# Folding and transposing the projected strip: PE transposes into the spare half of t_ps, halves summed on the vector engine, turn kept for the adjacency groups

A Trainium2 kernel in raw Bass, reviewed for correctness before it was run.

## The reference

~~~python
import numpy as np
import jax
import jax.numpy as jnp
def _softmax(x, axis=-1):
    return jax.nn.softmax(x, axis=axis)
def _gelu(x):
    return jax.nn.gelu(x, approximate=True)
def _silu(x):
    return jax.nn.silu(x)
def _sigmoid(x):
    return jax.nn.sigmoid(x)
def _layernorm(x, axis=-1, eps=1e-05):
    m = jnp.mean(x, axis=axis, keepdims=True)
    v = jnp.var(x, axis=axis, keepdims=True)
    return (x - m) / jnp.sqrt(v + eps)
def _scatter_add(tgt, idx, src, axis=0):
    return tgt.at[idx].add(src)
def _segment_sum(src, seg, n):
    return jax.ops.segment_sum(src, seg, n)
kernel_name = 'mk_adj_preln_d1_adj_r2_5b83a6'
def setup_inputs(seed: int=0):
    np.random.seed(seed)
    _w = jnp.asarray
    def _rec_inputs():
        import jax
        import jax.numpy as jnp
        _gk = jax.random.key(seed)
        x = 0.0001732 + 1 * jax.random.normal(jax.random.fold_in(_gk, 1), (5120, 64), jnp.float32)
        _a = jax.random.bernoulli(jax.random.fold_in(_gk, 2), 0.000390625, (5120, 5120))
        _af = _a.astype(jnp.float32)
        _af = _af * jax.random.uniform(jax.random.fold_in(_gk, 3), (5120, 5120), jnp.float32, 0.05, 0.02)
        adj = _af
        return (x, adj)
    x, adj = _rec_inputs()
    def _L0_gnn_setup():
        import jax, jax.numpy as jnp
        import numpy as np
        N_USERS = 2048
        N_ITEMS = 3072
        EMB = 64
        LN_EPS = 1e-05
        key = jax.random.key(seed)
        ks = jax.random.split(key, 10)
        N = N_USERS + N_ITEMS
        ego = jax.random.normal(ks[0], (N, EMB), jnp.float32)
        adj = (jax.random.uniform(ks[1], (N, N), jnp.float32) < 0.01).astype(jnp.float32) * 0.02
        xav = float(np.sqrt(6.0 / (EMB + EMB)))
        W_u = jax.random.uniform(ks[2], (EMB, EMB), jnp.float32, -xav, xav)
        W_i = jax.random.uniform(ks[3], (EMB, EMB), jnp.float32, -xav, xav)
        diag_u = jax.random.uniform(ks[4], (N_USERS,), jnp.float32, 0.99, 1.01)
        diag_i = jax.random.uniform(ks[5], (N_ITEMS,), jnp.float32, 0.99, 1.01)
        par_u = jax.random.uniform(ks[6], (2,), jnp.float32, 0.0, 0.99)
        par_i = jax.random.uniform(ks[7], (2,), jnp.float32, 0.0, 0.99)
        ln_gamma = jnp.ones((EMB,), jnp.float32)
        ln_beta = jnp.zeros((EMB,), jnp.float32)
        return {'ego_embeddings': ego, 'adj': adj, 'W_u': W_u, 'diag_u': diag_u, 'par_u': par_u, 'W_i': W_i, 'diag_i': diag_i, 'par_i': par_i, 'ln_gamma': ln_gamma, 'ln_beta': ln_beta}
    _L0_gnn_all = _L0_gnn_setup()
    _L0_gnn_in = {k: v for k, v in _L0_gnn_all.items() if k in ('W_u', 'diag_u', 'par_u', 'W_i', 'diag_i', 'par_i', 'ln_gamma', 'ln_beta')}
    del _L0_gnn_all
    return {'x': x, 'adj': adj, 'L0_gnn_W_u': _L0_gnn_in['W_u'], 'L0_gnn_diag_u': _L0_gnn_in['diag_u'], 'L0_gnn_par_u': _L0_gnn_in['par_u'], 'L0_gnn_W_i': _L0_gnn_in['W_i'], 'L0_gnn_diag_i': _L0_gnn_in['diag_i'], 'L0_gnn_par_i': _L0_gnn_in['par_i'], 'L0_gnn_ln_gamma': _L0_gnn_in['ln_gamma'], 'L0_gnn_ln_beta': _L0_gnn_in['ln_beta']}
def reference(x, adj, L0_gnn_W_u, L0_gnn_diag_u, L0_gnn_par_u, L0_gnn_W_i, L0_gnn_diag_i, L0_gnn_par_i, L0_gnn_ln_gamma, L0_gnn_ln_beta):
    import jax
    import jax.numpy as jnp
    def _L0_gnn_ref(ego_embeddings, adj, W_u, diag_u, par_u, W_i, diag_i, par_i, ln_gamma, ln_beta):
        import jax, jax.numpy as jnp
        import numpy as np
        N_USERS = 2048
        N_ITEMS = 3072
        EMB = 64
        LN_EPS = 1e-05
        nu = diag_u.shape[0]
        res = ego_embeddings
        ego_u = ego_embeddings[:nu]
        ego_i = ego_embeddings[nu:]
        u = par_u[0] * par_u[1] * (diag_u[:, None] * ego_u @ W_u) + ego_u
        i = par_i[0] * par_i[1] * (diag_i[:, None] * ego_i @ W_i) + ego_i
        e = jnp.concatenate([u, i], axis=0)
        h = adj @ (adj.T @ e)
        mu = jnp.mean(h, axis=-1, keepdims=True)
        var = jnp.var(h, axis=-1, keepdims=True)
        out = (h - mu) * jax.lax.rsqrt(var + LN_EPS) * ln_gamma + ln_beta + res
        return out
    h = jnp.maximum(_layernorm(x, axis=-1), 0.0)
    x = x + _L0_gnn_ref(h, adj, L0_gnn_W_u, L0_gnn_diag_u, L0_gnn_par_u, L0_gnn_W_i, L0_gnn_diag_i, L0_gnn_par_i, L0_gnn_ln_gamma, L0_gnn_ln_beta)
    return x
_drawn_inputs = setup_inputs
def setup_inputs(seed=0):
    import zlib
    import numpy as np
    out = dict(_drawn_inputs(seed))
    spreads = {'L0_gnn_ln_gamma': (1.0, 0.2), 'L0_gnn_ln_beta': (0.0, 0.1)}
    factors = {'L0_gnn_diag_u': 8.0, 'L0_gnn_W_i': 4.257, 'L0_gnn_diag_i': 8.0}
    for name, (base, spread) in spreads.items():
        noise = np.random.default_rng([zlib.crc32(name.encode()), seed]).standard_normal(out[name].shape)
        drawn = base * np.exp(spread * noise) if base else spread * noise
        out[name] = jnp.asarray(drawn.astype(out[name].dtype))
    for name, factor in factors.items():
        out[name] = (out[name] * factor).astype(out[name].dtype)
    return out
~~~

## The kernel before

This version passed the check below.

~~~python
import numpy as np
import concourse.bass as bass
from concourse import mybir
from contextlib import ExitStack
FP32 = mybir.dt.float32
ALU = mybir.AluOpType
ACT = mybir.ActivationFunctionType
AX = mybir.AxisListType
P = 128
N = 5120
D = 64
USERS = 2048
EPS = 1e-5
TILES = N // P
USER_TILES = USERS // P
ITEM_TILES = TILES - USER_TILES
CHUNK = 8
CHUNKS = TILES // CHUNK
W = 256
KB = W // P
STRIPS = N // W
PAIRS = STRIPS // 2
HALF = CHUNK // 2 * P
TURN = 16
Q = 32
QUADS = P // Q
PE_CHUNK = 0
BATCH = 2
BATCHES = (CHUNKS - 1) // BATCH
BATCH_COLS = BATCH * CHUNK * P
COPIES = [(u, a) for a in range(QUADS) for u in range(QUADS)]
POOL_COPIES, ACT_COPIES, DVE_COPIES = COPIES[0:2], COPIES[2:9], COPIES[9:16]
GROUP = 512 // P
GROUPS = CHUNK * KB // GROUP
USES = 1 + GROUPS
assert USES % 2 == 1
def gnn_kernel(nc, x, adj, w_u, diag_u, par_u, w_i, diag_i, par_i, gamma, beta, out, resid_dram):
    def rows_of(t, c):
        lo, hi = c * CHUNK, (c + 1) * CHUNK
        if hi <= USER_TILES:
            return t[0:USERS, :].rearrange("(p r) m -> p r m", r=USER_TILES)[:, lo:hi, :]
        lo, hi = lo - USER_TILES, hi - USER_TILES
        return t[USERS:N, :].rearrange("(p r) m -> p r m", r=ITEM_TILES)[:, lo:hi, :]
    adj_rows = [rows_of(adj, c) for c in range(CHUNKS)]
    x_rows = [rows_of(x, c) for c in range(CHUNKS)]
    out_rows = [rows_of(out, c) for c in range(CHUNKS)]
    resid_rows = [rows_of(resid_dram, c) for c in range(CHUNKS)]
    ctx = ExitStack()
    with ctx:
        def sb(name, shape):
            return ctx.enter_context(nc.sbuf_tensor(name, shape, FP32))
        def sem(name):
            return ctx.enter_context(nc.semaphore(name))
        a_in = sb("a_in", [P, 2 * CHUNKS, CHUNK, W])
        at_pe = sb("at_pe", [P, 2, KB, CHUNK * P])
        at_batch = sb("at_batch", [P, 2, BATCHES, KB, BATCH_COLS])
        moved = sb("moved", [P, BATCHES, KB * BATCH_COLS])
        e_sb = sb("e_sb", [P, TILES, D])
        tT_sb = sb("tT_sb", [P, W])
        t_sb = sb("t_sb", [P, KB, D])
        ident = sb("ident", [P, P])
        fold = sb("fold", [P, D])
        center = sb("center", [P, P])
        gamma_sb = sb("gamma_sb", [P, D])
        eps_sb = sb("eps_sb", [P, 1])
        zero_sb = sb("zero_sb", [P, 1])
        first = at_batch[:, 1, :, :, :].rearrange("p g k n -> p (g k n)")
        first_e = e_sb[:, :, :].rearrange("p r d -> p (r d)")
        last_ = a_in[:, 0:CHUNKS, :, :].rearrange("p s r m -> p (s r m)")
        def cut(base, at, *shape):
            n = int(np.prod(shape))
            v = base[:, at:at + n]
            if len(shape) == 2:
                v = v.rearrange("p (a b) -> p a b", b=shape[1])
            return v
        at = 0
        resid = cut(first, at, TILES, D); at += TILES * D
        h_sb = cut(first, at, TILES, D); at += TILES * D
        hT_sb = cut(first, at, 2, 512); at += 2 * 512
        sq0 = cut(first_e, 0, CHUNKS, 512)
        w2_u = cut(first, at, P); at += P
        w2_i = cut(first, at, P); at += P
        diag_sb = cut(first, at, TILES); at += TILES
        par_sb = cut(first, at, 4); at += 4
        par2_sb = cut(first, at, 2); at += 2
        beta_sb = cut(first, at, D); at += D
        sum0 = cut(first, at, TILES); at += TILES
        var0 = cut(first, at, TILES); at += TILES
        std0 = cut(first, at, TILES); at += TILES
        assert at <= BATCHES * KB * BATCH_COLS
        at = 0
        yT = cut(last_, at, CHUNKS, 512); at += CHUNKS * 512
        sq1 = cut(moved[:, 0, :], 0, CHUNKS, 512)
        y_sb = cut(last_, at, TILES, D); at += TILES * D
        var1 = cut(last_, at, CHUNKS, CHUNK); at += TILES
        std1 = cut(last_, at, CHUNKS, CHUNK); at += TILES
        resid1 = cut(last_, at, TILES, D); at += TILES * D
        assert at <= CHUNKS * CHUNK * W
        acc = ctx.enter_context(nc.psum_tensor("acc", [P, CHUNKS, 512], FP32))
        t_ps = ctx.enter_context(nc.psum_tensor("t_ps", [P, 512], FP32))
        turn = ctx.enter_context(nc.psum_tensor("turn", [P, 2, 512], FP32))
        x_landed = [sem(f"x_landed{c}") for c in range(CHUNKS)]
        small_landed = sem("small_landed")
        a_landed = [sem(f"a_landed{s}") for s in range(2 * CHUNKS)]
        consts_made = sem("consts_made")
        w2_zeroed = sem("w2_zeroed")
        pool_order = sem("pool_order")
        dve_order = sem("dve_order")
        act_order = sem("act_order")
        centered0 = sem("centered0")
        squared0 = sem("squared0")
        var0_made = sem("var0_made")
        std0_made = sem("std0_made")
        h_made = sem("h_made")
        h_transposed = sem("h_transposed")
        hT_copied = sem("hT_copied")
        hw_made = sem("hw_made")
        e_made = sem("e_made")
        resid_made = sem("resid_made")
        resid_parked = sem("resid_parked")
        resid_landed = [sem(f"resid_landed{c}") for c in range(CHUNKS)]
        projected = [[sem(f"projected{b}_{c}") for c in range(CHUNKS)] for b in range(2)]
        batch_moved = [[sem(f"batch_moved{b}_{g}") for g in range(BATCHES)] for b in range(2)]
        transposed = [[sem(f"transposed{b}_{g}") for g in range(BATCHES)] for b in range(2)]
        tT_copied = sem("tT_copied")
        turn_filled = sem("turn_filled")
        turn_emptied = sem("turn_emptied")
        applied = [sem(f"applied{b}") for b in range(2)]
        acc_final = sem("acc_final")
        yT_copied = sem("yT_copied")
        y_centered = sem("y_centered")
        squared1 = sem("squared1")
        var1_made = sem("var1_made")
        std1_made = sem("std1_made")
        y_scaled = sem("y_scaled")
        y_made = sem("y_made")
        out_stored = sem("out_stored")
        def quadrant_copy(b, g, u, a):
            slot = b * CHUNKS + 1 + g * BATCH
            src = a_in[u * Q:(u + 1) * Q, slot:slot + BATCH, :, :].rearrange(
                "p c r (k g i) -> p k (c r) g i", k=KB, g=QUADS)
            dst = moved[a * Q:(a + 1) * Q, g, :].rearrange("p (k r g i) -> p k r g i", k=KB, g=QUADS, i=Q)
            return dst[:, :, :, u, :], src[:, :, :, a, :]
        def wait_batch(engine, i, b, g, peeled):
            if not (peeled and b == 0):
                engine.wait_ge(transposed[1 - b][g], (i + b) * TURN)
            for c in range(1 + g * BATCH, 1 + (g + 1) * BATCH):
                engine.wait_ge(a_landed[b * CHUNKS + c], (i + 1) * TURN)
        with nc.Block() as block:
            @block.sync
            def _(sp):
                for c in range(CHUNKS):
                    sp.dma_start(resid[:, c * CHUNK:(c + 1) * CHUNK, :], x_rows[c]).then_inc(x_landed[c], 16)
                def load(b, c, column):
                    slot = b * CHUNKS + c
                    sp.dma_start(a_in[:, slot, :, :], adj_rows[c][:, :, bass.ds(column, W)])\
                        .then_inc(a_landed[slot], 16)
                for b in range(2):
                    for c in range(CHUNKS):
                        load(b, c, b * W)
                for c in range(CHUNKS):
                    sp.wait_ge(resid_made, c + 1)
                    sp.dma_start(resid_rows[c], resid[:, c * CHUNK:(c + 1) * CHUNK, :]).then_inc(resid_parked, 16)
                with sp.Fori(1, PAIRS) as i:
                    for b in range(2):
                        for c in range(CHUNKS):
                            if c != PE_CHUNK:
                                sp.wait_ge(batch_moved[b][(c - 1) // BATCH], i * TURN)
                            sp.wait_ge(projected[b][c], i * TURN)
                            load(b, c, (i * 2 + b) * W)
                sp.wait_ge(acc_final, 1)
                for c in range(CHUNKS):
                    sp.dma_start(resid1[:, c * CHUNK:(c + 1) * CHUNK, :], resid_rows[c]).then_inc(resid_landed[c], 16)
                for c in range(CHUNKS):
                    sp.wait_ge(y_made, c + 1)
                    sp.dma_start(out_rows[c], y_sb[:, c * CHUNK:(c + 1) * CHUNK, :]).then_inc(out_stored, 16)
                sp.wait_ge(out_stored, 16 * CHUNKS)
            @block.gpsimd
            def _(pool):
                g = nc.gpsimd
                g.memset(ident[:, :], 0.0).then_inc(pool_order, 1)
                g.memset(fold[:, :], 0.0).then_inc(pool_order, 1)
                g.memset(center[:, :], 0.0).then_inc(pool_order, 1)
                g.memset(w2_u, 0.0).then_inc(w2_zeroed, 1)
                g.memset(w2_i, 0.0).then_inc(w2_zeroed, 1)
                g.memset(eps_sb[:, :], EPS).then_inc(consts_made, 1)
                g.memset(zero_sb[:, :], 0.0).then_inc(pool_order, 1)
                pool.wait_ge(pool_order, 4)
                g.memset(center[0:D, 0:D], -1.0 / D).then_inc(pool_order, 1)
                g.memset(center[D:P, D:P], -1.0 / D).then_inc(pool_order, 1)
                pool.wait_ge(pool_order, 6)
                g.affine_select(out=ident[:, :], in_=ident[:, :], compare_op=ALU.not_equal, fill=1.0,
                                base=0, pattern=[[-1, P]], channel_multiplier=1).then_inc(consts_made, 1)
                g.affine_select(out=fold[:, :], in_=fold[:, :], compare_op=ALU.not_equal, fill=1.0,
                                base=0, pattern=[[-1, D]], channel_multiplier=1).then_inc(pool_order, 1)
                pool.wait_ge(pool_order, 7)
                g.affine_select(out=fold[:, :], in_=fold[:, :], compare_op=ALU.not_equal, fill=1.0,
                                base=-D, pattern=[[-1, D]], channel_multiplier=1).then_inc(consts_made, 1)
                g.affine_select(out=center[:, :], in_=center[:, :], compare_op=ALU.not_equal, fill=1.0 - 1.0 / D,
                                base=0, pattern=[[-1, P]], channel_multiplier=1).then_inc(consts_made, 1)
                def move_pair(i, peeled):
                    for b in range(2):
                        for g in range(BATCHES):
                            wait_batch(pool, i, b, g, peeled)
                            for n, (u, a) in enumerate(POOL_COPIES):
                                dst, src = quadrant_copy(b, g, u, a)
                                if n == 0:
                                    zero = zero_sb[u * Q:(u + 1) * Q, :].unsqueeze(2).unsqueeze(3).to_broadcast(
                                        [Q, KB, BATCH * CHUNK, Q])
                                    nc.gpsimd.tensor_tensor(dst, src, zero, ALU.subtract)\
                                        .then_inc(batch_moved[b][g], 1)
                                else:
                                    nc.gpsimd.tensor_copy(dst, src).then_inc(batch_moved[b][g], 1)
                for c in range(CHUNKS):
                    r = resid[:, c * CHUNK:(c + 1) * CHUNK, :]
                    pool.wait_ge(h_made, c + 1)
                    nc.gpsimd.tensor_tensor(r, r, h_sb[:, c * CHUNK:(c + 1) * CHUNK, :], ALU.add).then_inc(pool_order, 1)
                pool.wait_ge(small_landed, 16 * 10)
                for c in range(CHUNKS):
                    r = resid[:, c * CHUNK:(c + 1) * CHUNK, :]
                    pool.wait_ge(pool_order, 8 + c)
                    nc.gpsimd.tensor_tensor(r, r, beta_sb.unsqueeze(1).to_broadcast([P, CHUNK, D]), ALU.add)\
                        .then_inc(resid_made, 1)
                pool.wait_ge(consts_made, 4)
                pool.wait_ge(resid_made, CHUNKS)
                move_pair(0, True)
                with pool.Fori(1, PAIRS) as i:
                    move_pair(i, False)
                for g in range(BATCHES):
                    pool.wait_ge(batch_moved[1][g], PAIRS * TURN)
                for c in range(CHUNKS):
                    y = y_sb[:, c * CHUNK:(c + 1) * CHUNK, :]
                    pool.wait_ge(resid_landed[c], 16)
                    pool.wait_ge(y_scaled, c + 1)
                    nc.gpsimd.tensor_tensor(y, y, resid1[:, c * CHUNK:(c + 1) * CHUNK, :], ALU.add).then_inc(y_made, 1)
            @block.scalar
            def _(act):
                s = nc.scalar
                act.dma_start(diag_sb[:, 0:USER_TILES], diag_u.rearrange("(p r) -> p r", p=P)).then_inc(small_landed, 16)
                act.dma_start(diag_sb[:, USER_TILES:TILES], diag_i.rearrange("(p r) -> p r", p=P)).then_inc(small_landed, 16)
                act.dma_start(par_sb[:, 0:2], par_u.unsqueeze(0).to_broadcast([P, 2])).then_inc(small_landed, 16)
                act.dma_start(par_sb[:, 2:4], par_i.unsqueeze(0).to_broadcast([P, 2])).then_inc(small_landed, 16)
                act.dma_start(gamma_sb[:, :], gamma.unsqueeze(0).to_broadcast([P, D])).then_inc(small_landed, 16)
                act.dma_start(beta_sb, beta.unsqueeze(0).to_broadcast([P, D])).then_inc(small_landed, 16)
                act.wait_ge(w2_zeroed, 2)
                act.dma_start(w2_u[0:D, 0:D], w_u).then_inc(small_landed, 16)
                act.dma_start(w2_u[D:P, D:P], w_u).then_inc(small_landed, 16)
                act.dma_start(w2_i[0:D, 0:D], w_i).then_inc(small_landed, 16)
                act.dma_start(w2_i[D:P, D:P], w_i).then_inc(small_landed, 16)
                act.wait_ge(consts_made, 4)
                for c in range(CHUNKS):
                    act.wait_ge(centered0, c + 1)
                    s.activation(sq0[:, c, :], h_sb[:, c * CHUNK:(c + 1) * CHUNK, :].rearrange("p r d -> p (r d)"),
                                 ACT.Square).then_inc(squared0, 1)
                for c in range(CHUNKS):
                    act.wait_ge(var0_made, c + 1)
                    s.activation(std0[:, c * CHUNK:(c + 1) * CHUNK], var0[:, c * CHUNK:(c + 1) * CHUNK],
                                 ACT.Sqrt, scale=1.0 / D, bias=eps_sb[:, 0:1]).then_inc(std0_made, 1)
                for c in range(CHUNKS):
                    act.wait_ge(h_transposed, c + 1)
                    if c >= 2:
                        act.wait_ge(hw_made, c - 1)
                    s.copy(hT_sb[:, c % 2, :], turn[:, 0, :]).then_inc(hT_copied, 1)
                def take_t(st):
                    act.wait_ge(turn_filled, st * USES)
                    s.copy(t_sb[:, :, :].rearrange("p k d -> p (k d)"), turn[:, 0, 0:KB * D]).then_inc(turn_emptied, 1)
                def pair(i, peeled):
                    for b in range(2):
                        st = i * 2 + b
                        if not (peeled and b == 0):
                            take_t(st)
                        for n in range(GROUPS):
                            act.wait_ge(turn_filled, st * USES + 1 + n)
                            s.copy(at_pe[:, b, :, :].rearrange("p k n -> p (k n)")[:, n * 512:(n + 1) * 512],
                                   turn[:, (1 + n) % 2, :]).then_inc(turn_emptied, 1)
                        for g in range(BATCHES):
                            wait_batch(act, i, b, g, peeled)
                            for u, a in ACT_COPIES:
                                dst, src = quadrant_copy(b, g, u, a)
                                s.copy(dst, src).then_inc(batch_moved[b][g], 1)
                pair(0, True)
                with act.Fori(1, PAIRS) as i:
                    pair(i, False)
                take_t(STRIPS)
                def copy_yT(c):
                    act.wait_ge(acc_final, c + 1)
                    s.copy(yT[:, c, :], acc[:, c, :]).then_inc(yT_copied, 1)
                copy_yT(0)
                copy_yT(1)
                for c in range(CHUNKS):
                    act.wait_ge(y_centered, c + 1)
                    s.activation(sq1[:, c, :], acc[:, c, :], ACT.Square).then_inc(squared1, 1)
                    if c + 2 < CHUNKS:
                        copy_yT(c + 2)
                    act.wait_ge(var1_made, c + 1)
                    s.activation(std1[:, c, :], var1[:, c, :], ACT.Sqrt, scale=1.0 / D,
                                 bias=eps_sb[:, 0:1]).then_inc(std1_made, 1)
            @block.vector
            def _(dve):
                v = nc.vector
                done = [0]
                def ordered(ins):
                    done[0] += 1
                    ins.then_inc(dve_order, 1)
                    dve.wait_ge(dve_order, done[0])
                def tiles(t, c):
                    return t[:, c * CHUNK:(c + 1) * CHUNK, :]
                def per_tile(t, c):
                    return t[:, c * CHUNK:(c + 1) * CHUNK].unsqueeze(2).to_broadcast([P, CHUNK, D])
                for c in range(CHUNKS):
                    dve.wait_ge(x_landed[c], 16)
                    sums = sum0[:, c * CHUNK:(c + 1) * CHUNK]
                    ordered(v.reduce_sum(sums, tiles(resid, c), AX.X))
                    ordered(v.tensor_scalar(sums, sums, 1.0 / D, None, ALU.mult))
                    v.tensor_tensor(tiles(h_sb, c), tiles(resid, c), per_tile(sum0, c), ALU.subtract)\
                        .then_inc(centered0, 1)
                for c in range(CHUNKS):
                    dve.wait_ge(squared0, c + 1)
                    v.reduce_sum(var0[:, c * CHUNK:(c + 1) * CHUNK],
                                 sq0[:, c, :].rearrange("p (r d) -> p r d", d=D), AX.X).then_inc(var0_made, 1)
                dve.wait_ge(small_landed, 16 * 10)
                for j, (lo, hi) in enumerate(((0, USER_TILES), (USER_TILES, TILES))):
                    ordered(v.tensor_tensor(par2_sb[:, j:j + 1], par_sb[:, 2 * j:2 * j + 1],
                                            par_sb[:, 2 * j + 1:2 * j + 2], ALU.mult))
                    ordered(v.tensor_scalar(diag_sb[:, lo:hi], diag_sb[:, lo:hi], par2_sb[:, j:j + 1], None, ALU.mult))
                for c in range(CHUNKS):
                    dve.wait_ge(std0_made, c + 1)
                    r = std0[:, c * CHUNK:(c + 1) * CHUNK]
                    ordered(v.reciprocal(r, r))
                    v.scalar_tensor_tensor(out=tiles(h_sb, c), in0=tiles(h_sb, c), scalar=0.0,
                                           in1=per_tile(std0, c), op0=ALU.max, op1=ALU.mult).then_inc(h_made, 1)
                for c in range(CHUNKS):
                    dve.wait_ge(hw_made, c + 1)
                    ordered(v.tensor_tensor(tiles(e_sb, c), acc[:, c, :].rearrange("p (r d) -> p r d", d=D),
                                            per_tile(diag_sb, c), ALU.mult))
                    v.tensor_tensor(tiles(e_sb, c), tiles(e_sb, c), tiles(h_sb, c), ALU.add).then_inc(e_made, 1)
                def copy_batch(i, b, g, peeled=False):
                    wait_batch(dve, i, b, g, peeled)
                    for u, a in DVE_COPIES:
                        dst, src = quadrant_copy(b, g, u, a)
                        v.tensor_copy(dst, src).then_inc(batch_moved[b][g], 1)
                def transpose_batch(i, b, g):
                    dve.wait_ge(batch_moved[b][g], (i + 1) * TURN)
                    v.transpose(at_batch[:, b, g, :, :].rearrange("p k n -> p (k n)"), moved[:, g, :])\
                        .then_inc(transposed[b][g], TURN)
                def pair(i, peeled):
                    for b in range(2):
                        copy_batch(i, b, 0, peeled)
                        if peeled and b == 1:
                            dve.wait_ge(resid_parked, 16 * CHUNKS)
                        if not (peeled and b == 0):
                            transpose_batch(i + b - 1, 1 - b, 1)
                        copy_batch(i, b, 1, peeled)
                        dve.wait_ge(projected[b][CHUNKS - 1], (i + 1) * TURN)
                        v.tensor_copy(tT_sb[:, :], t_ps[:, 0:W]).then_inc(tT_copied, 1)
                        if not peeled:
                            dve.wait_ge(applied[b], i * TURN)
                        transpose_batch(i, b, 0)
                pair(0, True)
                with dve.Fori(1, PAIRS) as i:
                    pair(i, False)
                transpose_batch(PAIRS - 1, 1, 1)
                def by_half(t, c):
                    return tiles(t, c).rearrange("p (h r) d -> p r h d", h=2)
                for c in range(CHUNKS):
                    dve.wait_ge(squared1, c + 1)
                    v.reduce_sum(var1[:, c, :], sq1[:, c, :].rearrange("p (r d) -> p r d", d=D), AX.X)\
                        .then_inc(var1_made, 1)
                    dve.wait_ge(std1_made, c + 1)
                    ordered(v.reciprocal(std1[:, c, :], std1[:, c, :]))
                    rstd = std1[:, c, :].unsqueeze(2).to_broadcast([P, CHUNK, D])
                    ys = sq1[:, c, :].rearrange("p (r d) -> p r d", d=D)
                    ordered(v.tensor_tensor(ys, acc[:, c, :].rearrange("p (r d) -> p r d", d=D), rstd, ALU.mult))
                    v.tensor_tensor(by_half(y_sb, c), ys.rearrange("p (r h) d -> p r h d", h=2),
                                    gamma_sb[:, :].unsqueeze(1).unsqueeze(1).to_broadcast([P, CHUNK // 2, 2, D]),
                                    ALU.mult).then_inc(y_scaled, 1)
            @block.tensor
            def _(pe):
                t = nc.tensor
                pe.wait_ge(consts_made, 4)
                pe.wait_ge(small_landed, 16 * 10)
                for c in range(CHUNKS):
                    pe.wait_ge(h_made, c + 1)
                    if c:
                        pe.wait_ge(hT_copied, c)
                    for j in range(CHUNK // 2):
                        pairs = h_sb[:, c * CHUNK + 2 * j:c * CHUNK + 2 * j + 2, :].rearrange("p r d -> p (r d)")
                        ins = t.transpose(turn[:, 0, j * P:(j + 1) * P], pairs, ident[:, :])
                    ins.then_inc(h_transposed, 1)
                    pe.wait_ge(hT_copied, c + 1)
                    w2 = w2_u if c * CHUNK < USER_TILES else w2_i
                    for j in range(CHUNK // 2):
                        ins = t.matmul(acc[:, c, j * P:(j + 1) * P], hT_sb[:, c % 2, j * P:(j + 1) * P], w2,
                                       start=True, stop=True)
                    ins.then_inc(hw_made, 1)
                def fill_turn(st, slot, n, first_strip):
                    use = 1 + n
                    if use >= 2 and not (first_strip and use == 2):
                        pe.wait_ge(turn_emptied, st * USES + use - 2)
                    for j in range(GROUP):
                        r, k = (n * GROUP + j) % CHUNK, (n * GROUP + j) // CHUNK
                        ins = t.transpose(turn[:, use % 2, j * P:(j + 1) * P],
                                          a_in[:, slot, r, k * P:(k + 1) * P], ident[:, :])
                    ins.then_inc(turn_filled, 1)
                def project(st, i, b, first_strip=False):
                    for c in range(CHUNKS):
                        slot = b * CHUNKS + c
                        pe.wait_ge(a_landed[slot], (i + 1) * TURN)
                        if first_strip:
                            pe.wait_ge(e_made, c + 1)
                        for r in range(CHUNK):
                            if c == PE_CHUNK and r % 2 == 0:
                                fill_turn(st, slot, r // 2, first_strip)
                            o = (r % 2) * D
                            ins = t.matmul(t_ps[o:o + D, 0:W], e_sb[:, c * CHUNK + r, :], a_in[:, slot, r, :],
                                           start=(c == 0 and r < 2), stop=(c == CHUNKS - 1 and r >= CHUNK - 2))
                        ins.then_inc(projected[b][c], TURN)
                def turn_t(st):
                    pe.wait_ge(tT_copied, st + 1)
                    pe.wait_ge(turn_emptied, (st + 1) * USES - 1)
                    for k in range(KB):
                        ins = t.matmul(turn[:, 0, k * D:(k + 1) * D], tT_sb[:, k * P:(k + 1) * P], fold[:, :],
                                       start=True, stop=True)
                    ins.then_inc(turn_filled, 1)
                def apply(st, i, b, begin=False, end=False):
                    pe.wait_ge(turn_emptied, (st + 1) * USES)
                    for c in range(CHUNKS):
                        g, n = divmod(c - 1, BATCH)
                        if c != PE_CHUNK and n == 0:
                            pe.wait_ge(transposed[b][g], (i + 1) * TURN)
                        for k in range(KB):
                            for hf in range(2):
                                if c == PE_CHUNK:
                                    rows = at_pe[:, b, k, hf * HALF:(hf + 1) * HALF]
                                else:
                                    o = n * CHUNK * P + hf * HALF
                                    rows = at_batch[:, b, g, k, o:o + HALF]
                                ins = t.matmul(acc[hf * D:(hf + 1) * D, c, :], t_sb[:, k, :], rows,
                                               start=(begin and k == 0), stop=(end and k == KB - 1))
                        if end:
                            ins.then_inc(acc_final, 1)
                    if not end:
                        ins.then_inc(applied[b], TURN)
                project(0, 0, 0, first_strip=True)
                turn_t(0)
                project(1, 0, 1)
                apply(0, 0, 0, begin=True)
                with pe.Fori(1, PAIRS) as i:
                    turn_t(i * 2 - 1)
                    project(i * 2, i, 0)
                    apply(i * 2 - 1, i - 1, 1)
                    turn_t(i * 2)
                    project(i * 2 + 1, i, 1)
                    apply(i * 2, i, 0)
                turn_t(STRIPS - 1)
                apply(STRIPS - 1, PAIRS - 1, 1, end=True)
                for c in range(CHUNKS):
                    pe.wait_ge(yT_copied, c + 1)
                    for r in range(CHUNK // 2):
                        ins = t.matmul(acc[:, c, r * P:(r + 1) * P], yT[:, c, r * P:(r + 1) * P], center[:, :],
                                       start=True, stop=True)
                    ins.then_inc(y_centered, 1)
_INS = ['x', 'adj', 'L0_gnn_W_u', 'L0_gnn_diag_u', 'L0_gnn_par_u', 'L0_gnn_W_i', 'L0_gnn_diag_i', 'L0_gnn_par_i',
        'L0_gnn_ln_gamma', 'L0_gnn_ln_beta']
def kernel(**inputs):
    import numpy as _np
    import concourse.bacc as _bacc
    from concourse import mybir as _mybir
    from concourse.bass_utils import run_bass_kernel_spmd as _run
    nc = _bacc.Bacc("TRN2", target_bir_lowering=False, num_devices=1)
    arrays, args = {}, []
    for name in _INS:
        a = _np.ascontiguousarray(inputs[name])
        arrays[f"in_{name}_dram"] = a
        args.append(nc.dram_tensor(f"in_{name}_dram", a.shape, _mybir.dt.from_np(a.dtype), kind="ExternalInput").ap())
    out = nc.dram_tensor("out_0_dram", (N, D), _mybir.dt.float32, kind="ExternalOutput").ap()
    resid = nc.dram_tensor("resid_dram", (N, D), _mybir.dt.float32, kind="Internal").ap()
    gnn_kernel(nc, *args, out, resid)
    r = _run(nc, [arrays], core_ids=[0])
    return r.results[0]["out_0_dram"]
~~~

## The change

The change takes the turned strip out of the `turn` rotation, so its two banks serve only the four adjacency transpose groups of each strip. `turn_t` now transposes `tT_sb` with `ident` into the unused columns of `t_ps`. The vector engine's `add_halves` sums the two 64-column halves into `t_sb`, replacing the matmul with `fold` and the scalar engine's `take_t`. This drops the `fold` constant, relieves the scalar engine of one copy per strip, and lets the tensor engine run through the next projection without waiting for that copy.

~~~diff
--- before.py
+++ after.py
@@ -31,10 +31,9 @@
 COPIES = [(u, a) for a in range(QUADS) for u in range(QUADS)]
 POOL_COPIES, ACT_COPIES, DVE_COPIES = COPIES[0:2], COPIES[2:9], COPIES[9:16]
 GROUP = 512 // P
 GROUPS = CHUNK * KB // GROUP
-USES = 1 + GROUPS
-assert USES % 2 == 1
+assert GROUPS % 2 == 0
 def gnn_kernel(nc, x, adj, w_u, diag_u, par_u, w_i, diag_i, par_i, gamma, beta, out, resid_dram):
     def rows_of(t, c):
         lo, hi = c * CHUNK, (c + 1) * CHUNK
         if hi <= USER_TILES:
@@ -58,9 +57,8 @@
         e_sb = sb("e_sb", [P, TILES, D])
         tT_sb = sb("tT_sb", [P, W])
         t_sb = sb("t_sb", [P, KB, D])
         ident = sb("ident", [P, P])
-        fold = sb("fold", [P, D])
         center = sb("center", [P, P])
         gamma_sb = sb("gamma_sb", [P, D])
         eps_sb = sb("eps_sb", [P, 1])
         zero_sb = sb("zero_sb", [P, 1])
@@ -105,9 +103,8 @@
         consts_made = sem("consts_made")
         w2_zeroed = sem("w2_zeroed")
         pool_order = sem("pool_order")
         dve_order = sem("dve_order")
-        act_order = sem("act_order")
         centered0 = sem("centered0")
         squared0 = sem("squared0")
         var0_made = sem("var0_made")
         std0_made = sem("std0_made")
@@ -124,8 +121,10 @@
         transposed = [[sem(f"transposed{b}_{g}") for g in range(BATCHES)] for b in range(2)]
         tT_copied = sem("tT_copied")
         turn_filled = sem("turn_filled")
         turn_emptied = sem("turn_emptied")
+        t_turned = sem("t_turned")
+        t_made = sem("t_made")
         applied = [sem(f"applied{b}") for b in range(2)]
         acc_final = sem("acc_final")
         yT_copied = sem("yT_copied")
         y_centered = sem("y_centered")
@@ -178,25 +177,19 @@
             @block.gpsimd
             def _(pool):
                 g = nc.gpsimd
                 g.memset(ident[:, :], 0.0).then_inc(pool_order, 1)
-                g.memset(fold[:, :], 0.0).then_inc(pool_order, 1)
                 g.memset(center[:, :], 0.0).then_inc(pool_order, 1)
                 g.memset(w2_u, 0.0).then_inc(w2_zeroed, 1)
                 g.memset(w2_i, 0.0).then_inc(w2_zeroed, 1)
                 g.memset(eps_sb[:, :], EPS).then_inc(consts_made, 1)
                 g.memset(zero_sb[:, :], 0.0).then_inc(pool_order, 1)
-                pool.wait_ge(pool_order, 4)
+                pool.wait_ge(pool_order, 3)
                 g.memset(center[0:D, 0:D], -1.0 / D).then_inc(pool_order, 1)
                 g.memset(center[D:P, D:P], -1.0 / D).then_inc(pool_order, 1)
-                pool.wait_ge(pool_order, 6)
+                pool.wait_ge(pool_order, 5)
                 g.affine_select(out=ident[:, :], in_=ident[:, :], compare_op=ALU.not_equal, fill=1.0,
                                 base=0, pattern=[[-1, P]], channel_multiplier=1).then_inc(consts_made, 1)
-                g.affine_select(out=fold[:, :], in_=fold[:, :], compare_op=ALU.not_equal, fill=1.0,
-                                base=0, pattern=[[-1, D]], channel_multiplier=1).then_inc(pool_order, 1)
-                pool.wait_ge(pool_order, 7)
-                g.affine_select(out=fold[:, :], in_=fold[:, :], compare_op=ALU.not_equal, fill=1.0,
-                                base=-D, pattern=[[-1, D]], channel_multiplier=1).then_inc(consts_made, 1)
                 g.affine_select(out=center[:, :], in_=center[:, :], compare_op=ALU.not_equal, fill=1.0 - 1.0 / D,
                                 base=0, pattern=[[-1, P]], channel_multiplier=1).then_inc(consts_made, 1)
                 def move_pair(i, peeled):
                     for b in range(2):
@@ -217,12 +210,12 @@
                     nc.gpsimd.tensor_tensor(r, r, h_sb[:, c * CHUNK:(c + 1) * CHUNK, :], ALU.add).then_inc(pool_order, 1)
                 pool.wait_ge(small_landed, 16 * 10)
                 for c in range(CHUNKS):
                     r = resid[:, c * CHUNK:(c + 1) * CHUNK, :]
-                    pool.wait_ge(pool_order, 8 + c)
+                    pool.wait_ge(pool_order, 6 + c)
                     nc.gpsimd.tensor_tensor(r, r, beta_sb.unsqueeze(1).to_broadcast([P, CHUNK, D]), ALU.add)\
                         .then_inc(resid_made, 1)
-                pool.wait_ge(consts_made, 4)
+                pool.wait_ge(consts_made, 3)
                 pool.wait_ge(resid_made, CHUNKS)
                 move_pair(0, True)
                 with pool.Fori(1, PAIRS) as i:
                     move_pair(i, False)
@@ -246,9 +239,9 @@
                 act.dma_start(w2_u[0:D, 0:D], w_u).then_inc(small_landed, 16)
                 act.dma_start(w2_u[D:P, D:P], w_u).then_inc(small_landed, 16)
                 act.dma_start(w2_i[0:D, 0:D], w_i).then_inc(small_landed, 16)
                 act.dma_start(w2_i[D:P, D:P], w_i).then_inc(small_landed, 16)
-                act.wait_ge(consts_made, 4)
+                act.wait_ge(consts_made, 3)
                 for c in range(CHUNKS):
                     act.wait_ge(centered0, c + 1)
                     s.activation(sq0[:, c, :], h_sb[:, c * CHUNK:(c + 1) * CHUNK, :].rearrange("p r d -> p (r d)"),
                                  ACT.Square).then_inc(squared0, 1)
@@ -260,29 +253,23 @@
                     act.wait_ge(h_transposed, c + 1)
                     if c >= 2:
                         act.wait_ge(hw_made, c - 1)
                     s.copy(hT_sb[:, c % 2, :], turn[:, 0, :]).then_inc(hT_copied, 1)
-                def take_t(st):
-                    act.wait_ge(turn_filled, st * USES)
-                    s.copy(t_sb[:, :, :].rearrange("p k d -> p (k d)"), turn[:, 0, 0:KB * D]).then_inc(turn_emptied, 1)
                 def pair(i, peeled):
                     for b in range(2):
                         st = i * 2 + b
-                        if not (peeled and b == 0):
-                            take_t(st)
                         for n in range(GROUPS):
-                            act.wait_ge(turn_filled, st * USES + 1 + n)
+                            act.wait_ge(turn_filled, st * GROUPS + n + 1)
                             s.copy(at_pe[:, b, :, :].rearrange("p k n -> p (k n)")[:, n * 512:(n + 1) * 512],
-                                   turn[:, (1 + n) % 2, :]).then_inc(turn_emptied, 1)
+                                   turn[:, n % 2, :]).then_inc(turn_emptied, 1)
                         for g in range(BATCHES):
                             wait_batch(act, i, b, g, peeled)
                             for u, a in ACT_COPIES:
                                 dst, src = quadrant_copy(b, g, u, a)
                                 s.copy(dst, src).then_inc(batch_moved[b][g], 1)
                 pair(0, True)
                 with act.Fori(1, PAIRS) as i:
                     pair(i, False)
-                take_t(STRIPS)
                 def copy_yT(c):
                     act.wait_ge(acc_final, c + 1)
                     s.copy(yT[:, c, :], acc[:, c, :]).then_inc(yT_copied, 1)
                 copy_yT(0)
@@ -342,11 +329,17 @@
                 def transpose_batch(i, b, g):
                     dve.wait_ge(batch_moved[b][g], (i + 1) * TURN)
                     v.transpose(at_batch[:, b, g, :, :].rearrange("p k n -> p (k n)"), moved[:, g, :])\
                         .then_inc(transposed[b][g], TURN)
+                def add_halves(st):
+                    dve.wait_ge(t_turned, st + 1)
+                    halves = t_ps[:, W:W + KB * P].rearrange("p (k h d) -> p k d h", k=KB, h=2)
+                    v.reduce_sum(t_sb[:, :, :], halves, AX.X).then_inc(t_made, 1)
                 def pair(i, peeled):
                     for b in range(2):
                         copy_batch(i, b, 0, peeled)
+                        if not (peeled and b == 0):
+                            add_halves(i * 2 + b - 1)
                         if peeled and b == 1:
                             dve.wait_ge(resid_parked, 16 * CHUNKS)
                         if not (peeled and b == 0):
                             transpose_batch(i + b - 1, 1 - b, 1)
@@ -358,8 +351,9 @@
                         transpose_batch(i, b, 0)
                 pair(0, True)
                 with dve.Fori(1, PAIRS) as i:
                     pair(i, False)
+                add_halves(STRIPS - 1)
                 transpose_batch(PAIRS - 1, 1, 1)
                 def by_half(t, c):
                     return tiles(t, c).rearrange("p (h r) d -> p r h d", h=2)
                 for c in range(CHUNKS):
@@ -376,9 +370,9 @@
                                     ALU.mult).then_inc(y_scaled, 1)
             @block.tensor
             def _(pe):
                 t = nc.tensor
-                pe.wait_ge(consts_made, 4)
+                pe.wait_ge(consts_made, 3)
                 pe.wait_ge(small_landed, 16 * 10)
                 for c in range(CHUNKS):
                     pe.wait_ge(h_made, c + 1)
                     if c:
@@ -393,14 +387,13 @@
                         ins = t.matmul(acc[:, c, j * P:(j + 1) * P], hT_sb[:, c % 2, j * P:(j + 1) * P], w2,
                                        start=True, stop=True)
                     ins.then_inc(hw_made, 1)
                 def fill_turn(st, slot, n, first_strip):
-                    use = 1 + n
-                    if use >= 2 and not (first_strip and use == 2):
-                        pe.wait_ge(turn_emptied, st * USES + use - 2)
+                    if not (first_strip and n < 2):
+                        pe.wait_ge(turn_emptied, st * GROUPS + n - 1)
                     for j in range(GROUP):
                         r, k = (n * GROUP + j) % CHUNK, (n * GROUP + j) // CHUNK
-                        ins = t.transpose(turn[:, use % 2, j * P:(j + 1) * P],
+                        ins = t.transpose(turn[:, n % 2, j * P:(j + 1) * P],
                                           a_in[:, slot, r, k * P:(k + 1) * P], ident[:, :])
                     ins.then_inc(turn_filled, 1)
                 def project(st, i, b, first_strip=False):
                     for c in range(CHUNKS):
@@ -416,15 +409,15 @@
                                            start=(c == 0 and r < 2), stop=(c == CHUNKS - 1 and r >= CHUNK - 2))
                         ins.then_inc(projected[b][c], TURN)
                 def turn_t(st):
                     pe.wait_ge(tT_copied, st + 1)
-                    pe.wait_ge(turn_emptied, (st + 1) * USES - 1)
                     for k in range(KB):
-                        ins = t.matmul(turn[:, 0, k * D:(k + 1) * D], tT_sb[:, k * P:(k + 1) * P], fold[:, :],
-                                       start=True, stop=True)
-                    ins.then_inc(turn_filled, 1)
+                        ins = t.transpose(t_ps[:, W + k * P:W + (k + 1) * P], tT_sb[:, k * P:(k + 1) * P],
+                                          ident[:, :])
+                    ins.then_inc(t_turned, 1)
                 def apply(st, i, b, begin=False, end=False):
-                    pe.wait_ge(turn_emptied, (st + 1) * USES)
+                    pe.wait_ge(turn_emptied, (st + 1) * GROUPS)
+                    pe.wait_ge(t_made, st + 1)
                     for c in range(CHUNKS):
                         g, n = divmod(c - 1, BATCH)
                         if c != PE_CHUNK and n == 0:
                             pe.wait_ge(transposed[b][g], (i + 1) * TURN)
~~~

## The check

The check is the build for the chip, then a run in the instruction-level simulator with its race detector on. The run must end, and the outputs must be finite and agree with the reference within bounds. The ways it can end:

A. it passes
B. a data race: two accesses to the same memory (SBUF, PSUM or DRAM) that nothing orders, a PSUM bank conflict among them
C. a semaphore race: a wait that different increments can meet, or an increment or clear that is not ordered with a wait and can change what the wait sees
D. deadlock or hang: instructions wait on each other for ever, whether the build finds the cycle, the simulator stops, or the run times out
E. NaN or inf turns up in an output or on the way
F. wrong values: finite, but they differ from the reference by more than the check allows
G. a read of memory that was never written or still holds another tile's data, or an access out of bounds
H. the build refuses the kernel: no space, an operand or instruction that the hardware rules do not allow, or a check of the builder such as low-precision accumulation
I. the chip stops the program with an error

## The review, before the run

Sizes: STRIPS is 20, PAIRS 10, GROUPS 4. `acc` takes five PSUM banks, `t_ps` one and `turn` two, so all eight are in use.

**t_ps, the riskiest place.** The bank now has two roles. `project` accumulates in `t_ps[o:o + D, 0:W]`, columns 0 to 255 on all partitions. `turn_t` writes `t_ps[:, W + k * P:W + (k + 1) * P]`, columns 256 to 511. 512 fp32 columns are exactly one 2 KiB bank.

- The `tT_sb` copy reads columns 0 to 255 after `projected[b][CHUNKS - 1]`. `turn_t` waits for `tT_copied`, so that read is alone in the bank.
- `add_halves(st)` reads columns 256 to 511 after `t_turned >= st + 1`.
- After `turn_t(st)` the tensor engine goes directly into `project(st + 1)`. That waits only for `a_landed`, for `turn_emptied` inside `fill_turn`, and in the first strip for `e_made`. None of these follows `add_halves(st)`.
- The only wait on `t_made` is in `apply(st)`, which comes after the whole of `project(st + 1)`.

The vector read and the tensor writes therefore share bank and quadrants with no order between them. The bytes are disjoint, but the Trainium skill's PSUM page says disjoint columns of one bank and quadrant still collide.

The overlap is also probable in time. After copying `tT_sb`, DVE runs a 4096-element transpose and seven 1024-element quadrant copies, roughly 11 µs, before `add_halves`. In that window PE is inside the 40 fp32 matmuls of `project(st + 1)`, whose accumulation group is open. The previous version kept each bank to one engine at a time: the turned strip lived in `turn` bank 0, guarded by `turn_emptied`.

**Same bytes of t_ps.** `turn_t(st + 1)` follows `apply(st)`, which waits for `t_made >= st + 1`. Overwriting the halves is safe. A start flag clears bits, not data, so values in columns 256 to 511 survive `project`.

**turn counts.** Group n uses bank `n % 2`. Its last user there is two groups earlier, so it needs `st*4 + n - 1` empties, which is what the wait asks. Skipping n < 2 in the first strip is safe because PE waited for `hT_copied` 5. ACT waits for `st*4 + n + 1`, and `apply` for `(st + 1)*4`. All agree.

**at_pe.** Without `take_t`, ACT writes `at_pe[b]` for strip st after a fill inside `project(st)`. That follows `apply(st - 2)` in PE order. Safe.

**t_sb.** `add_halves(st)` waits for `turn_t(st)`, which follows `apply(st - 1)`, the last reader. `apply(st)` waits for `t_made`. Safe.

**tT_sb.** The copy for strip st waits for `project(st)`, issued after `turn_t(st - 1)`. Safe.

**Deadlock.** `add_halves(st - 1)` needs `turn_t(st - 1)`, which comes after `apply(st - 2)`. That needs `transposed` for strip st - 2 and `t_made` of st - 1, both issued by DVE no later than during strip st - 1. The tail calls `add_halves(19)` before the last batch transpose, while `turn_t(19)` needs only `apply(18)` and `tT_copied` 20. No cycle.

**Constants.** `consts_made` reaches 3 from `eps_sb`, `ident` and `center`. `pool_order` reaches 3, then 5, then 6 + c. No use of `fold` or `USES` remains.

**Layout and numerics.** The transpose gives `[p, k, h*64 + d]`. The view `p k d h` summed over X gives `[P, KB, D]`, the same sum as the `fold` matmul. There is one PSUM input and the shapes match.

Least trust: `add_halves` reading `t_ps[:, W:W + KB * P]` beside the next strip's `project`. A pass would require the race detector to compare PSUM only by byte.

A 14%, B 77%, C 1%, D 2%, E 1%, F 1%, G 2%, H 1%, I 1%

Forecast: B

## The result

The version failed with a data race.

~~~text
PsumBankConflict: PSUM bank conflict (core 0): DVE READ(t_ps) and the earlier PE WRITE(t_ps) both use PSUM bank 5, partitions 0-31, and nothing orders them: the earlier instruction is PE instruction #109 and engine DVE is only synchronized with PE instructions through #98. Two engines may not access one 2048-byte PSUM bank within the same 32-partition quadrant at the same time, reads included and whether or not their bytes overlap (here partitions 0-63 on PE and 0-127 on DVE): the bank is one single-ported RAM per partition and the hardware does not arbitrate. On trn2 the NEFF runs to completion and NRT reports TRAINIUM_NC_ERROR_TYPE_PSUM_COLLISION (NRT_EXEC_COMPLETED_WITH_ERR, code 1004), a colliding read can return corrupted data and a colliding Activation or DVE write is mostly dropped; measured for every pairing of a PE write, an Activation read or write and a DVE read or write in one block, clean across quadrants and across banks. Order the two with a semaphore wait, or put them on different banks. (neuron-cc's scheduler fences such pairs, in a pass concourse does not run; Tile serializes the accesses to each PSUM bank.)
Prior Instruction I-911 :  PE Matmult out=[dt.float32@t_ps_set:[[512, 64], [1, 256]]] in=[dt.float32@a_in_set+10752:[[20480, 128], [1, 256]], dt.float32@e_sb_set+128:[[2560, 128], [1, 64]]] start_tensor_calc=False stop_tensor_calc=False tile_size=(128, 64) tile_position=(0, 0) 
Current Instruction I-632 : DVE TensorReduce wait:S[t_turned]>=1 out=[dt.float32@t_sb_set:[[128, 128], [1, 128]]] in=[dt.float32@t_ps_set+256:[[512, 128], [128, 2], [1, 64], [64, 2]]] op=AluOpType.add axis=AxisListType.X  update:S[t_made]++1
~~~

## The repair

A later version passed the same check. Against the failing version:

~~~diff
--- before.py
+++ after.py
@@ -25,6 +25,7 @@
 Q = 32
 QUADS = P // Q
 PE_CHUNK = 0
+TURN_AT = 2
 BATCH = 2
 BATCHES = (CHUNKS - 1) // BATCH
 BATCH_COLS = BATCH * CHUNK * P
@@ -165,7 +166,7 @@
                         for c in range(CHUNKS):
                             if c != PE_CHUNK:
                                 sp.wait_ge(batch_moved[b][(c - 1) // BATCH], i * TURN)
-                            sp.wait_ge(projected[b][c], i * TURN)
+                            sp.wait_ge(projected[b][max(c, TURN_AT)], i * TURN)
                             load(b, c, (i * 2 + b) * W)
                 sp.wait_ge(acc_final, 1)
                 for c in range(CHUNKS):
@@ -332,7 +333,7 @@
                         .then_inc(transposed[b][g], TURN)
                 def add_halves(st):
                     dve.wait_ge(t_turned, st + 1)
-                    halves = t_ps[:, W:W + KB * P].rearrange("p (k h d) -> p k d h", k=KB, h=2)
+                    halves = turn[:, 0, 0:KB * P].rearrange("p (k h d) -> p k d h", k=KB, h=2)
                     v.reduce_sum(t_sb[:, :, :], halves, AX.X).then_inc(t_made, 1)
                 def pair(i, peeled):
                     for b in range(2):
@@ -390,6 +391,8 @@
                 def fill_turn(st, slot, n, first_strip):
                     if not (first_strip and n < 2):
                         pe.wait_ge(turn_emptied, st * GROUPS + n - 1)
+                        if n == 0:
+                            pe.wait_ge(t_made, st)
                     for j in range(GROUP):
                         r, k = (n * GROUP + j) % CHUNK, (n * GROUP + j) // CHUNK
                         ins = t.transpose(turn[:, n % 2, j * P:(j + 1) * P],
@@ -402,16 +405,17 @@
                         if first_strip:
                             pe.wait_ge(e_made, c + 1)
                         for r in range(CHUNK):
-                            if c == PE_CHUNK and r % 2 == 0:
-                                fill_turn(st, slot, r // 2, first_strip)
+                            if c == TURN_AT and r % 2 == 0:
+                                fill_turn(st, b * CHUNKS + PE_CHUNK, r // 2, first_strip)
                             o = (r % 2) * D
                             ins = t.matmul(t_ps[o:o + D, 0:W], e_sb[:, c * CHUNK + r, :], a_in[:, slot, r, :],
                                            start=(c == 0 and r < 2), stop=(c == CHUNKS - 1 and r >= CHUNK - 2))
                         ins.then_inc(projected[b][c], TURN)
                 def turn_t(st):
                     pe.wait_ge(tT_copied, st + 1)
+                    pe.wait_ge(turn_emptied, (st + 1) * GROUPS)
                     for k in range(KB):
-                        ins = t.transpose(t_ps[:, W + k * P:W + (k + 1) * P], tT_sb[:, k * P:(k + 1) * P],
+                        ins = t.transpose(turn[:, 0, k * P:(k + 1) * P], tT_sb[:, k * P:(k + 1) * P],
                                           ident[:, :])
                     ins.then_inc(t_turned, 1)
                 def apply(st, i, b, begin=False, end=False):
~~~

## Which parts matter

Each of these was run through the same check:

- only the part of the repair at lines 28 to 28 (from `BATCH = 2`) of the failing version: failed with a data race, as before
- only the part of the repair at lines 335 to 335 (from `halves = t_ps[:, W:W + KB * P].rearrange("p (k h d) -> p k d h", k=KB,`) of the failing version: failed with a data race ("PsumBankConflict: PSUM bank conflict (core 0): DVE READ(turn) and the earlier PE WRITE(turn) both use PSUM bank 6, partitions 0-31, and nothing orders them: the earlier instruction is PE instruction #102 and engine DVE is only synchronized with PE instructions through #98. Two engines may not access one 2048-byte PSUM bank within the same 32-partition quadrant at the same time, reads included and whether or not their bytes overlap (here partitions 0-127 on PE and 0-127 on DVE): the bank is one single-ported RAM per partition and the hardware does not arb")
- only the part of the repair at lines 393 to 393 (from `for j in range(GROUP):`) of the failing version: passed the check
- only the part of the repair at lines 413 to 414 (from `for k in range(KB):`) of the failing version: failed with a data race, as before

## Why

**The fault.** `t_ps` is one 2 KiB bank with two roles. `project` accumulates in it with `t.matmul(t_ps[o:o + D, 0:W], ...)`. `turn_t` writes its other half, and `add_halves` reads that half through `halves = t_ps[:, W:W + KB * P]...`.

DVE orders its read after the transposes with `dve.wait_ge(t_turned, st + 1)`. Nothing orders the next projection after that read. `t_made` is awaited only in `apply(st)`, and the calls run `turn_t(0)`, `project(1, 0, 1)`, `apply(0, 0, 0, begin=True)`.

**The message, counted.**
- The opening PE loop issues 5 × (4 + 4) = 40 transposes and matmuls.
- `project(0)` issues 40 matmuls and 16 transposes, reaching #96.
- `turn_t(0)` issues two transposes, #97 and #98. The last raises `t_turned`, hence "synchronized with PE instructions through #98".
- `project(1)` issues four transposes (#99 to #102), matmuls r = 0 and 1 (#103, #104), four transposes (#105 to #108), then matmul r = 2, which is #109.

The operands agree. `a_in_set+10752` is slot 5 (10240) plus 2 × 256, and `e_sb_set+128` is 2 × 64. So the pair is `add_halves(0)` against `project(1)`, chunk 0, r = 2. The columns are disjoint, but the bank and quadrant are shared.

**The repair.** The part at line 393 passed alone. It puts `pe.wait_ge(t_made, st)` under `if n == 0:` in `fill_turn`. In the failing version `fill_turn` for n = 0 runs at chunk 0, r = 0, before the projection's first matmul. The whole of `project(st)` therefore follows `add_halves(st - 1)`. `t_made` is raised by the `reduce_sum` itself, so this is a true order and a cure.

Line 335 alone moves the read to `turn[:, 0, ...]` and fails on bank 6 against PE #102. By the count, that is the last transpose of `project(1)`'s first group. A read of `turn` bank 0 thus races with the refill of that bank when the `t_made` wait is absent. In that run `turn_t` still wrote `t_ps`, so the values it read there could not have been right either.

Lines 413 to 414 alone move the transposes but leave `add_halves` reading `t_ps`, so the race stays. The constant at line 28 alone changes nothing.

In the full repair the turned strip lives in `turn` bank 0, guarded on one side by `turn_emptied` and on the other by `t_made`. Moving the fill to chunk `TURN_AT` lets chunks 0 and 1 of the projection run before that wait. The loader's `max(c, TURN_AT)` is then needed because chunk 0's slot is read until chunk 2. By reading, these lines serve overlap and the new layout; they are not needed for a pass. Neither was run alone, and no time was measured.

**Not settled.** It is not shown that the two accesses overlapped in time. After r = 3, `fill_turn` for n = 2 waits for `turn_emptied` to reach 5. That is ACT's first group copy of strip 1, which follows its 14 quadrant copies of strip 0. Both messages name the last PE write to their bank, in partitions 0-31, before that wait. PE may therefore have been standing there when DVE read.

## On a chip

Yes, whenever the two accesses meet in time: the Trainium skill's PSUM page measures a TensorE write against a VectorE read of one bank and quadrant, disjoint columns included, as a reported collision that completes with status 1004, and the reader mostly gets wrong data. Here that could put wrong sums into `t_sb`. Whether this kernel's timing makes them meet on a chip is not shown by any run.

## The review in hindsight

The review named the right bank, pair and missing wait. The deciding step was to list everything `project(st + 1)` waits for, conclude "None of these follows `add_halves(st)`", and then apply the bank-and-quadrant rule rather than compare bytes.

One claim went further than the code carries. The review said that in DVE's window "PE is inside the 40 fp32 matmuls of `project(st + 1)`". Those matmuls are interleaved with `fill_turn`. For n = 2, with `st` now the strip being projected, it needs `turn_emptied >= st * GROUPS + 1`, and in strip 1 that comes only after ACT's 14 quadrant copies of the strip before. PE can therefore stand still after r = 3. The counted instruction #109 is r = 2, the last write to partitions 0-63 before that wait, which fits a stalled PE better than a busy one. The lack of order, which the forecast rests on, is unaffected.

## What to carry to other kernels

When a change places a second use in the spare columns of a PSUM bank, check order per bank and 32-partition quadrant, because disjoint columns give no protection between two engines. Ask not only what the reader waits for, but also which later write to that bank waits for the reader, and whether that wait comes before the first such write in program order. Moving the data to another bank does not help if that bank is also refilled without waiting for the reader, as the run of line 335 alone suggests.
